# A change to a kernel

A Trainium2 kernel in raw Bass. Each change is traced through the code before it is run; then its result is given, and at the end why.

## The inputs

The reference program's inputs, by name, type and shape:

~~~text
x: float32 [3125, 128]
src: int32 [100000]
dst: int32 [100000]
edge_weight: float32 [100000]
edge_weight1: float32 [100000, 1]
L0_gnn_W1: float32 [128, 128]
L0_gnn_W2: float32 [128, 128]
L0_gnn_w_ih: float32 [384, 256]
L0_gnn_w_hh: float32 [384, 128]
L0_gnn_b_ih: float32 [384]
L0_gnn_b_hh: float32 [384]
L1_gnn_alpha_logits: float32 [4]
L2_gnn_Wq_w: float32 [128, 256]
L2_gnn_Wq_b: float32 [256]
L2_gnn_Wk_w: float32 [128, 256]
L2_gnn_Wk_b: float32 [256]
L2_gnn_Wo_w: float32 [1280, 128]
L2_gnn_Wo_b: float32 [128]
L3_gnn_msg_w1: float32 [257, 128]
L3_gnn_msg_b1: float32 [128]
L3_gnn_msg_w2: float32 [128, 128]
L3_gnn_msg_b2: float32 [128]
L3_gnn_upd_w1: float32 [256, 128]
L3_gnn_upd_b1: float32 [128]
L3_gnn_upd_w2: float32 [128, 128]
L3_gnn_upd_b2: float32 [128]
~~~

## The kernel

This version passes the check below. Parts that the changes do not touch are left out, as marked.

~~~python
import concourse.bass as bass
from concourse import mybir
from contextlib import ExitStack
F32 = mybir.dt.float32
F16 = mybir.dt.float16
BF16 = mybir.dt.bfloat16
I32 = mybir.dt.int32
I16 = mybir.dt.int16
ALU = mybir.AluOpType
ACT = mybir.ActivationFunctionType
AX = mybir.AxisListType
N = 3125
# ... lines 13 to 16 left out
WPB = 10
WIN = (12, 13)
NW = NB * WPB
# ... lines 20 to 37 left out
SLOTS = 4
CHUNKS = [(c, min(512, N - c)) for c in range(0, N, 512)]
GROUPS = [(g, min(4, NB - g)) for g in range(0, NB, 4)]
class Counter:
    def __init__(self, eng):
        self.eng = eng
        self.reg = eng.alloc_register()
        eng.reg_mov(self.reg, 0)
    def next(self):
        self.eng.reg_add(self.reg, self.reg, 1)
        return self.eng.snap(self.reg)
class Chain:
    def __init__(self, eng, sem):
        self.eng, self.sem, self.n = eng, sem, 0
# ... lines 52 to 85 left out
def half(tile, i):
    return tile[:].bitcast(BF16).rearrange("p (k two) -> p k two", two=2)[:, :, i]
def setup_phase(nc, g, dr, io):
    with Phase(nc, "setup") as ph:
# ... lines 90 to 133 left out
        def pair(k):
            return ps[:, 2 * k:2 * k + 2, :].rearrange("p a k -> p (a k)")[:, 0:NT]
        def place(k, c):
# ... lines 137 to 157 left out
        def _(pool):
# ... lines 159 to 181 left out
            pool.memset(g.spans[:], 0).then_inc(s_lim, 1)
            pool.memset(g.counts[:], 0).then_inc(s_lim, 1)
            pool.memset(half(g.one_w3, 1), 1.0)
# ... lines 185 to 190 left out
            for i, part in enumerate((half(g.w12, 1), half(g.w12, 0))):
# ... lines 192 to 194 left out
        def _(pe):
            pe.wait_ge(s_const, 3)
            def turned(i, a):
                for c in range(CT):
                    last = pe.transpose(place(i, c), a[:, c, :], g.ident[:])
# ... lines 200 to 204 left out
            for i in range(2):
# ... lines 206 to 208 left out
                for c in range(CT):
                    last = pe.matmul(place(0 if i else 3, c), ones[:], diag[:, i, c, :], start=True, stop=True)
# ... lines 211 to 219 left out
        def _(a):
            by_parts(a, g.x, io["x"].rearrange("(b p) d -> p b d", p=B), s_x)
            for i, out in enumerate((g.dst, src_t, w_t)):
                a.wait_ge(s_tr, i + 1)
                a.activation(out[:], pair(i), ACT.Copy).then_inc(s_out, 1)
            a.wait_ge(s_out, 3)
            a.activation(half(g.w12, 1), w_t[:], ACT.Copy).then_inc(s_cut, 1)
# ... lines 227 to 232 left out
            a.activation(half(g.w12, 0), w_t[:], ACT.Copy).then_inc(s_cut, 1)
# ... lines 234 to 236 left out
            a.activation(half(g.one_w3, 0), w_t[:], ACT.Copy)
            a.wait_ge(s_r, 1)
            for b in range(NB):
                a.activation(g.h[:, b, 0:D], g.x[:, b, :], ACT.Relu, bias=mr[:, b:b + 1], scale=r[:, b:b + 1])
        @block.vector
        def _(v):
# ... lines 243 to 263 left out
            for i in range(2):
                v.wait_ge(s_bc, i + 1)
                for k in range(2):
                    at = 2 * i + k
                    do(v.scalar_tensor_tensor(pt[at][:], pair(0 if i else 3), thr[:, at:at + 1], pid[:],
# ... lines 269 to 280 left out
            for k, (i, op) in enumerate(((1, ALU.min), (0, ALU.max))):
                v.tensor_reduce(g.ends[:, k, :], pair(0 if i else 3)[0:1, :].rearrange("a (n t) -> a n t", t=4), AX.X, op)
            v.wait_ge(s_row, 1)
            row = ps[0:1, 2, :]
            v.tensor_copy(g.spans[0:1, 2:2 + NW].rearrange("a (e q) -> a e q", q=2),
                          row[:, 0:2 * SPANS].rearrange("a (q e) -> a e q", q=2)[:, 0:NW // 2, :])
            v.tensor_copy(g.counts[0:1, 0:WPB // 2], row[:, COUNTS_AT:COUNTS_AT + WPB // 2])
            v.tensor_copy(g.counts[0:1, 8:8 + 144].rearrange("a (p i) -> a p i", i=12)[:, :, 0:WPB],
                          row[:, COUNTS_AT + WPB // 2:COUNTS_AT + NW // 2].rearrange("a (p i) -> a p i", i=WPB))
# ... lines 290 to 318 left out
        do(pool.tensor_scalar(ends[:], ends[:], ROUND, ROUND, ALU.add, ALU.subtract))
        do(pool.tensor_scalar(ends[:, 0, :], ends[:, 0, :], float(RANGE), 1.0, ALU.mult, ALU.add))
        do(pool.tensor_tensor(ends[:, 0, :], ends[:, 0, :], ends[:, 1, :], ALU.add))
        do(pool.tensor_copy(g.groups[:], ends[:, 0, :]))
    return run
class bias_rows:
    def __init__(self, g, io, w, ph, work):
        self.g, self.io, self.w = g, io, w
        n = g.bias_rows.shape[1]
        self.left = work[0:1, 0:n]
        parts = work[0:1, n:n + 3 * n // 2].bitcast(BF16)
        self.parts = [parts[:, i * n:(i + 1) * n] for i in range(3)]
        self.s_bin, self.s_bias, self.s_rows = ph.sem("bin"), ph.sem("bias"), ph.sem("bias_rows")
    def wait(self, eng):
        eng.wait_ge(self.s_rows, 48)
    def pool(self, pool):
        g, w, left = self.g, self.w, self.left
        rows = [self.io[name].rearrange("(a k) -> a k", a=1) for name in ("Wq_b", "Wk_b", "mb1")]
        for at, k, row in zip((BIAS_QK, BIAS_QK + HEADS * D, BIAS_MESSAGE, BIAS_EDGE), (HEADS * D, HEADS * D, D, D),
                              (*rows, self.io["mw1"][2 * D:2 * D + 1, :])):
            pool.dma_start(left[:, at:at + k], row).then_inc(self.s_bin, 16)
        do = Chain(pool, self.s_bias)
        do(pool.tensor_copy(left[:, 0:D], w.bih[0:1, 2 * D:3 * D]))
        do(pool.tensor_tensor(left[:, D:3 * D], w.bih[0:1, 0:2 * D], w.bhh[0:1, 0:2 * D], ALU.add))
        do(pool.tensor_copy(left[:, 3 * D:4 * D], w.bhh[0:1, 2 * D:3 * D]))
        pool.wait_ge(self.s_bin, 64)
        for i, part in enumerate(self.parts):
            do(pool.tensor_copy(part, left))
            if i < 2:
                do(pool.tensor_tensor(left, left, part, ALU.subtract))
            pool.dma_start(g.bias_rows[i:i + 1, :], part).then_inc(self.s_rows, 16)
        pool.wait_ge(self.s_rows, 48)
class Norm:
    SQUARES = 18
    SCALED = 10
    def __init__(self, ph, x, out):
        self.x, self.out = x, out
        self.xc = ph.sb("norm_xc", [B, NB, D])
        self.sq = ph.sb("norm_sq", [B, NB, D])
        self.m = ph.sb("norm_m", [B, NB])
        self.var = ph.sb("norm_var", [B, NB])
        self.r = ph.sb("norm_r", [B, NB])
        self.s_mean, self.s_var, self.s_v, self.s_sd, self.s_r, self.s_d = (
            ph.sem(n) for n in ("norm_mean", "norm_var", "norm_v", "norm_sd", "norm_r", "norm_d"))
        self.s_done = [ph.sem(f"norm{i}") for i in range(2)]
    def wait(self, eng):
        for sem in self.s_done:
            eng.wait_ge(sem, 1)
    def vector(self, v):
        x, xc, sq, m, var, r = self.x, self.xc, self.sq, self.m, self.var, self.r
        own = slice(self.SQUARES, NB)
        do = Chain(v, self.s_d)
        do(v.tensor_reduce(m[:], x[:], AX.X, ALU.add))
        v.tensor_scalar(m[:], m[:], -1.0 / D, None, ALU.mult).then_inc(self.s_mean, 1)
        v.wait_ge(self.s_mean, 1)
        do(v.tensor_tensor(xc[:], x[:], bc(m[:], D), ALU.add))
        do(v.tensor_tensor(sq[:, own, :], xc[:, own, :], xc[:, own, :], ALU.mult))
        do(v.tensor_reduce(var[:, own], sq[:, own, :], AX.X, ALU.add))
        v.wait_ge(self.s_var, 1)
        v.tensor_scalar(var[:], var[:], 1.0 / D, EPS, ALU.mult, ALU.add).then_inc(self.s_v, 1)
        v.wait_ge(self.s_sd, 1)
        v.reciprocal(r[:], var[:]).then_inc(self.s_r, 1)
        v.wait_ge(self.s_r, 1)
        for b in range(self.SCALED, NB):
            last = v.tensor_scalar(self.out[:, b, 0:D], xc[:, b, :], r[:, b:b + 1], 0.0, ALU.mult, ALU.max)
        last.then_inc(self.s_done[0], 1)
    def scalar(self, a):
        a.wait_ge(self.s_mean, 1)
        for b in range(self.SQUARES):
            last = a.activation(self.sq[:, b, :], self.x[:, b, :], ACT.Square, bias=self.m[:, b:b + 1],
                                accum_out=self.var[:, b:b + 1])
        last.then_inc(self.s_var, 1)
        a.wait_ge(self.s_v, 1)
        a.activation(self.var[:], self.var[:], ACT.Sqrt).then_inc(self.s_sd, 1)
        a.wait_ge(self.s_r, 1)
        for b in range(self.SCALED):
            last = a.activation(self.out[:, b, 0:D], self.xc[:, b, :], ACT.Relu, scale=self.r[:, b:b + 1])
        last.then_inc(self.s_done[1], 1)
class Spans:
    def __init__(self, eng, g):
# ... lines 399 to 417 stand in the diff
    def __init__(self, eng, g):
# ... lines 419 to 446 stand in the diff
        adj = [ph.sb(f"adj{i}", [128, NB, B]) for i in range(2)]
        cnt = [[ph.sb(f"cnt{i}{k}", [128, NB, B], BF16) for k in range(2)] for i in range(2)]
        adj_t = [ph.sb(f"adj_t{i}", [B, N]) for i in range(2)]
        rowsum = ph.sb("rowsum", [B, NB, NB])
        minus = ph.sb("minus", [128, 128], BF16)
        ps = ph.ps()
        s_free = [ph.sem(f"free{s}") for s in range(SLOTS)]
        s_lanes = [ph.sem(f"lanes{s}") for s in range(SLOTS)]
        s_keys = [ph.sem(f"keys{s}") for s in range(SLOTS)]
        s_scaled = [ph.sem(f"scaled{s}") for s in range(SLOTS)]
        s_opened = ph.sem("opened")
        s_weight = ph.sem("weight")
        s_high = ph.sem("high")
        s_rest = ph.sem("rest")
        s_low = ph.sem("low")
        s_tr = ph.sem("tr")
        s_moved = [ph.sem(f"moved{i}") for i in range(2)]
        s_n1 = ph.sem("n1")
        s_n1c = ph.sem("n1c")
        s_sum = ph.sem("sum")
        s_adjout = [ph.sem(f"adjout{i}") for i in range(2)]
        s_cntout = [ph.sem(f"cntout{i}") for i in range(2)]
        s_weights = ph.sem("weights")
        s_minus = ph.sem("minus")
        s_tick = ph.sem("tick")
        block = ph.ctx.enter_context(nc.Block())
        NG = len(GROUPS)
        MOVES = [[2, 6], [0, 1, 3, 4, 5]]
        OF = [len(m) for m in MOVES]
        N1_UP_TO = [0, 4, 7, 10, 13, 16, 19, 22, 25, 25]
        SUM_AT = (2, 4, 6, 8, 9)
        TR, N1 = 6, 7
        def weight_bank(j):
            return j % 2
        def count_bank(j, parity):
            return 2 + (j + 2 * (parity or 0)) % 4
        def in_psum(bank, j):
            return ps[:, bank, 0:KW[j % 2]].rearrange("p (k h) -> p h k", h=NB)
        def in_block(tile, j):
            at = (j // 2) * sum(WIN) + (j % 2) * WIN[0]
            return tile[:, :, at:at + WIN[j % 2]]
        def before(d, j, parity, back):
            if j >= back:
                return j - back, parity or 0, d
            return WPB + j - back, 1 - (parity or 0), d - 1
        def blocks(eng, block_of):
            block_of(0, None, 0)
            with eng.Fori(0, NB // 2) as pair:
                block_of(pair * 2 + 1, 1, pair)
                block_of(pair * 2 + 2, 0, pair)
        def move(eng, copy, f, parity, pair, part, i):
            b0, n = GROUPS[i]
            if i == MOVES[part][0]:
                eng.wait_ge(s_adjout[parity], pair * LANDED + 1)
            eng.wait_ge(s_tr, f * NG + (i + 1))
            copy(adj_t[parity][:, b0 * B:(b0 + n) * B], ps[0:B, TR, 0:n * B]).then_inc(s_moved[part], 1)
        @block.vector
        def _(v):
# ... lines 505 to 512 stand in the diff
                    v.tensor_scalar(keys[s][:, 0:KW[q] + q], g.key_id[:, 0:KW[q] + q], g.key[:, at],
                                    g.win_base[:, q, bass.ds(e, 1)], ALU.subtract, ALU.is_equal).then_inc(s_keys[s], 1)
                return tile
            def row_sums(f, parity, i):
                at = slice(5 * i, 5 * i + 5)
                last = v.tensor_reduce(rowsum[:, bass.ds(f, 1), at].rearrange("p a k -> p (a k)"),
                                       adj[parity][0:B, at, :], AX.X, ALU.add)
                if i == 4:
# ... lines 521 to 528 stand in the diff
                        if j in SUM_AT:
                            row_sums(d - 1, 1 - parity, SUM_AT.index(j))
            v.sem_inc(s_sum, 1)
            blocks(v, block_of)
            v.wait_ge(s_weight, NW)
            for i in range(5):
                row_sums(NB - 1, 0, i)
            for i in MOVES[0]:
                move(v, v.tensor_copy, NB - 1, 0, NB // 2, 0, i)
            v.wait_ge(s_sum, NB + 1)
            v.tensor_reduce(g.wsum_src[:], rowsum[:].rearrange("p f h -> p h f"), AX.X, ALU.add)
# ... lines 540 to 550 stand in the diff
                    a.wait_ge(s_cntout[parity], (pair + 1 - parity) * (2 * LANDED) + 1)
                    a.wait_ge(s_n1, d)
                    a.wait_ge(s_sum, d)
                a.activation(in_block(cnt[parity][0], j), in_psum(count_bank(j, parity), j), ACT.Copy,
                             accum_out=g.winsum[:, bass.ds(w, 1)]).then_inc(s_high, 1)
                a.activation(in_block(adj[parity], j), in_psum(weight_bank(j), j), ACT.Copy).then_inc(s_weight, 1)
            def low(w, j, parity):
                a.wait_ge(s_rest, w + 1)
                a.activation(in_block(cnt[parity][1], j), in_psum(count_bank(j, parity), j), ACT.Copy).then_inc(s_low, 1)
            def n1_out(f):
                a.wait_ge(s_n1, f + 2)
                a.activation(g.n1[:, bass.ds(f, 1), :].rearrange("p a k -> p (a k)"), ps[0:B, N1, 0:D + 1],
                             ACT.Copy).then_inc(s_n1c, 1)
            def copy(out, in_):
                return a.activation(out, in_, ACT.Copy)
# ... lines 566 to 572 stand in the diff
                    if j >= 2 or parity is not None:
                        low(w - 2, *before(d, j, parity, 2)[:2])
                    if parity is not None:
                        if 1 <= j <= NG and j - 1 in MOVES[1]:
                            move(a, copy, d - 1, 1 - parity, pair, 1, j - 1)
                        if j == WPB - 1:
                            n1_out(d - 1)
            a.sem_inc(s_n1c, 1)
            blocks(a, block_of)
            out_of_psum(NW - 1, WPB - 1, 0, None, None)
            for j in (WPB - 2, WPB - 1):
                low(NW - WPB + j, j, 0)
            for i in MOVES[1]:
                move(a, copy, NB - 1, 0, NB // 2, 1, i)
            n1_out(NB - 1)
        @block.tensor
        def _(pe):
# ... lines 590 to 597 stand in the diff
                    if first:
                        done.then_inc(s_opened, 1)
                    pe.matmul(ps[:, weight_bank(j), 0:KW[j % 2]], half(lanes[s], 0), keys[s][:, 0:KW[j % 2]],
                              start=first, stop=False, skip_group_check=True)
                    pe.wait_ge(s_scaled[s], n)
                    for i in range(2):
                        last = pe.matmul(ps[:, weight_bank(j), 0:KW[j % 2]], half(scaled[s], i),
                                         keys[s][:, 0:KW[j % 2]], start=False, stop=False, skip_group_check=True)
                    last.then_inc(s_free[s], 1)
                return tile
            def rest(w, j, parity):
                pe.wait_ge(s_high, w + 1)
                pe.matmul(in_psum(count_bank(j, parity), j), minus[:], in_block(cnt[parity][0], j), start=False, stop=True,
                          skip_group_check=True).then_inc(s_rest, 1)
            def transposed_group(f, parity, i):
                held = (i - 1) % NG
                part = 0 if held in MOVES[0] else 1
                nth = MOVES[part].index(held) + 1 if i else 0
                pe.wait_ge(s_moved[part], f * OF[part] + (nth + 1))
                b0, n = GROUPS[i]
                for k in range(n):
                    last = pe.transpose(ps[0:B, TR, k * B:(k + 1) * B], adj[parity][0:B, b0 + k, :],
                                        g.ident[0:B, 0:B])
                last.then_inc(s_tr, 1)
            def neighbours(f, parity, j):
                if j == 1:
                    pe.wait_ge(s_n1c, f + 1)
                for k in range(N1_UP_TO[j - 1], N1_UP_TO[j]):
                    last = pe.matmul(ps[0:B, N1, 0:D + 1], adj[parity][0:B, k, :], g.h[:, k, :], start=k == 0,
                                     stop=k == NB - 1)
                    if k == NB - 1:
                        last.then_inc(s_n1, 1)
            def finish(f, parity, j):
                if j == 1:
                    pe.wait_ge(s_weight, f * WPB + WPB)
                if 1 <= j <= NG:
                    transposed_group(f, parity, j - 1)
                if j >= 1:
                    neighbours(f, parity, j)
            def block_of(d, parity, pair):
                for j in range(WPB):
                    w = d * WPB + j
                    def before_first():
                        if j >= 2 or parity is not None:
                            pe.wait_ge(s_weight, w - 1)
                        if j >= 4 or parity is not None:
                            pe.wait_ge(s_low, w - 3)
                    def after_first():
                        if j >= 2 or parity is not None:
# ... lines 647 to 653 stand in the diff
            for part in range(2):
                pe.sem_inc(s_moved[part], 1)
            blocks(pe, block_of)
            pe.drain().then_inc(s_opened, 1)
            for j in (WPB - 2, WPB - 1):
                rest(NW - WPB + j, j, 0)
            for j in range(1, WPB):
                finish(NB - 1, 0, j)
        @block.sync
        def _(sp):
            load_gate_weights(sp, io, w, s_weights)
            for i in range(2):
                sp.sem_inc(s_adjout[i], 1)
                sp.sem_inc(s_cntout[i], 1)
            def out_of(d, parity):
                sp.wait_ge(s_high, sp.snap(d * WPB + WPB))
                sp.wait_ge(s_low, sp.snap(d * WPB + WPB))
                sp.sem_inc(s_tick, 1)
                for i in range(2):
                    by_parts(sp, dr.cnt[i, bass.ds(d, 1), :, :].rearrange("a p n -> p (a n)"),
                             cnt[parity][i][0:B].rearrange("p h k -> p (h k)"), s_cntout[parity])
                for part in range(2):
                    sp.wait_ge(s_moved[part], sp.snap(d * OF[part] + (OF[part] + 1)))
                    sp.sem_inc(s_tick, 1)
                by_parts(sp, dr.adj_t[bass.ds(d, 1), :, :].rearrange("a p n -> p (a n)"), adj_t[parity][:], s_adjout[parity])
            with sp.Fori(0, NB // 2) as pair:
                out_of(pair * 2, 0)
                out_of(pair * 2 + 1, 1)
            out_of(NB - 1, 0)
            for i in range(2):
                sp.wait_ge(s_cntout[i], (NB + 1 - i) // 2 * (2 * LANDED) + 1)
                sp.wait_ge(s_adjout[i], (NB + 1 - i) // 2 * LANDED + 1)
            sp.wait_ge(s_weights, 7 * 16)
class Obj:
    pass
def program(nc, io, out):
    ctx = ExitStack()
    Phase.used.clear()
    with ctx:
        def sb(name, shape, dt=F32):
            return ctx.enter_context(nc.sbuf_tensor(name, shape, dt))
        g, dr, w = Obj(), Obj(), Obj()
        dr.cnt = nc.dram_tensor("cnt_panels", (2, NB, B, N), BF16, kind="Internal").ap()
        dr.adj_t = nc.dram_tensor("adj_rows", (NB, B, N), F32, kind="Internal").ap()
        dr.dst_rows = nc.dram_tensor("dst_rows", (NT * 128,), I16, kind="Internal").ap()
        dr.ea_rows = nc.dram_tensor("ea_rows", (9, NT * 128), BF16, kind="Internal").ap()
        dr.table = nc.dram_tensor("src_table", (N, D), F32, kind="Internal").ap()
        g.x = sb("x", [B, NB, D])
        g.h = sb("h", [B, NB, D + 1])
        g.ident = sb("ident", [128, 128])
        g.dst = sb("dst", [128, NT])
        g.src_idx = sb("src_idx", [128, NT], I32)
        g.block_base = sb("block_base", [128, NB])
        g.groups = sb("groups", [1, NT // 4], I32)
        g.spans = sb("spans", [1, 260], I32)
        g.counts = sb("counts", [1, 160], I32)
        g.n1 = sb("n1", [B, NB, D + 1])
        g.wsum_src = sb("wsum_src", [B, NB])
        g.winsum = sb("winsum", [128, NW])
        g.deg = sb("deg", [B, NB])
        g.bias_rows = sb("bias_rows", [3, BIAS_EDGE + D], BF16)
        with ExitStack() as gates:
            def sb_gates(name, shape, dt=F32):
                return gates.enter_context(nc.sbuf_tensor(name, shape, dt))
            g.dst_raw = sb_gates("dst_raw", [128, CT, 128], I32)
            g.ea_raw = sb_gates("ea_raw", [128, CT, 128])
            w.sides = [sb_gates(f"w_side{i}", [D, D]) for i in range(2)]
            w.ih = sb_gates("w_ih", [128, 3, 2 * D])
            w.hh = sb_gates("w_hh", [128, 3, D])
            w.bih = sb_gates("w_bih", [3, 3 * D])
            w.bhh = sb_gates("w_bhh", [3, 3 * D])
            w.alpha = sb_gates("w_alpha", [B, 4])
            g.ends = sb_gates("ends", [1, 2, NT // 4])
            with ExitStack() as building:
                def sb_build(name, shape, dt=F32):
                    return building.enter_context(nc.sbuf_tensor(name, shape, dt))
                g.key_id = sb_build("key_id", [128, KEVEN], F16)
                g.key = sb_build("key", [128, NT])
                g.win_base = sb_build("win_base", [128, 2, NW // 2])
                g.lane = sb_build("lane", [128, NT])
                g.w12 = sb_build("w12", [128, NT])
# ... lines 735 to 751 left out
def propagation_phase(nc, g, dr, io, w, y):
    R, PER = 5, 5
# ... lines 754 to 766 left out
    with Phase(nc, "prop") as ph:
# ... lines 768 to 786 left out
        s_one = ph.sem("one")
# ... lines 788 to 949 left out
        def _(a):
            def copy(out, in_):
                return a.activation(out, in_, ACT.Copy)
# ... lines 953 to 955 left out
            for s in range(NB + 5):
# ... lines 957 to 979 left out
                if step == 4:
                    a.wait_ge(s_r, i + 1)
                    for b in range(PER * i, PER * i + PER):
                        last = a.activation(y[0:B, b, :], g.x[:, b, :], ACT.Relu, bias=mr[:, b:b + 1],
                                            scale=r[:, b:b + 1])
# ... lines 985 to 1053 left out
def query_key_phase(nc, g, io, a2):
    with Phase(nc, "qk") as ph:
# ... lines 1056 to 1071 left out
        s_one = ph.sem("one")
# ... lines 1073 to 1079 left out
        s_free = ph.sem("free")
# ... lines 1081 to 1085 left out
        pairs = [(b, min(2, NB - b)) for b in range(0, NB, 2)]
# ... lines 1087 to 1103 left out
        def _(pe):
# ... lines 1105 to 1112 left out
            def turn_queries(p):
                b0, n = pairs[p]
# ... lines 1115 to 1127 left out
            for b in range(NB):
                if b % 4 == 0:
                    moved(pe, b // 4)
                if b >= BANKS:
                    pe.wait_ge(s_free, b - BANKS + 1)
# ... lines 1133 to 1143 left out
            for p in range((NB - 4) // 2, len(pairs)):
                turn_queries(p)
        @block.scalar
        def _(a):
            norm.scalar(a)
            def move(k):
                b0, n = GROUPS[k]
                a.wait_ge(s_tr, k + 1)
                a.activation(h_t[:, b0 * B:(b0 + n) * B], ps[:, TB + k % 2, 0:n * B], ACT.Copy).then_inc(s_c[0], 1)
# ... lines 1153 to 1170 left out
        def _(v):
# ... lines 1172 to 1181 left out
            def move_queries(p):
                b0, n = pairs[p]
# ... lines 1184 to 1191 left out
            for b in range(NB):
# ... lines 1193 to 1198 left out
                for i, out in enumerate((q[:, b % RING, :], a2.ks[:, b, :])):
# ... lines 1200 to 1202 left out
                    last.then_inc(s_unit if i == 0 else s_free, 1)
                if b >= 6 and b % 2 == 0:
                    move_queries((b - 6) // 2)
            for p in range((NB - 5) // 2, len(pairs)):
                move_queries(p)
def orders_phase(nc, g, dr, io, a2, a3):
    K = ORDER
    W = HEADS * D
    R, BANKS, RING = 5, 4, 4
# ... lines 1212 to 1243 left out
    with Phase(nc, "orders") as ph:
# ... lines 1245 to 1333 left out
        def _(sp):
            nparts = sp.value_load(a2.nparts[0:1, 0:1], min_val=1, max_val=2)
            rounds = Counter(sp)
            with sp.Fori(0, K):
                with sp.Fori(0, NB // R) as s:
                    with sp.Fori(0, nparts) as q:
                        n = rounds.next()
                        for i in range(R):
# ... lines 1342 to 1346 left out
                            by_parts(sp, panel[i], dr.cnt[bass.ds(q, 1), bass.ds(s * R + i, 1), :, :]
# ... lines 1348 to 1355 left out
        def _(pe):
# ... lines 1357 to 1370 left out
            def first():
# ... lines 1372 to 1509 left out
            first()
# ... lines 1511 to 1536 left out
        def _(a):
            for i in range(CUTS + 2):
                if i < CUTS:
                    a.activation(x_in[0][:, cut(i), 0, D:W], g.h[:, cut(i), 0:D], ACT.Copy).then_inc(s_part[0], 1)
                for t in (range(2 * i, min(2 * i + 2, NG)) if i < 4 else ()):
# ... lines 1542 to 1545 left out
                    a.activation(t_t[t % 2][:, 0:n, :].rearrange("p a k -> p (a k)"), ps[:, AT + t % 2, 0:n * B], ACT.Copy,
                                 accum_out=by_block[:, 0, t:t + 1]).then_inc(s_tc, 1)
                if i == 3:
                    a.wait_ge(s_kv, 1)
                    a.activation(a2.kv[:], ps[:, KV, 0:HEADS * HW[0]], ACT.Copy).then_inc(s_kvc, 1)
                for p in (1, 2):
                    if 0 <= i - p < CUTS:
                        a.wait_ge(s_left[p - 1], i - p + 1)
                        a.activation(x_in[0][:, cut(i - p), p, D:W], rest_h[:, cut(i - p), :],
                                     ACT.Copy).then_inc(s_part[p], 1)
            def part(p, k, j, out, in_):
                a.activation(out, in_, ACT.Copy).then_inc(s_part[p], 1)
            def end_moved(e):
# ... lines 1559 to 1561 left out
                for i, at in enumerate(places(e)):
                    last = a.activation(h_t[:, at, :], ps[:, TR, i * B:(i + 1) * B], ACT.Copy)
                last.then_inc(s_htc, 1)
            def end_out(e):
# ... lines 1566 to 1568 left out
                a.activation(src[:, blocks(e), :], out[:, :, 0, :], ACT.Copy).then_inc(s_src, n)
                a.activation(a3.u0[:, ENDS[e][0] * B:(ENDS[e][-1] + 1) * B], ps[:, KV, 0:n * B], ACT.Copy)
                a.activation(a3.q_parts[:, blocks(e), 0, :], out[:, :, 1, :], ACT.Copy).then_inc(s_q[0], 1)
                a.wait_ge(s_ql, e + 1)
                for j, at in zip(ENDS[e], places(e)):
                    last = a.activation(a3.q_parts[:, j, 1, :], q_left[:, at, :], ACT.Copy)
                last.then_inc(s_q[1], 1)
            def end_norm(e):
# ... lines 1577 to 1587 left out
                for j, at in zip(ENDS[e], places(e)):
                    a.activation(h_ring[:, at, :], g.x[:, j, :], ACT.Relu, bias=mr[:, j:j + 1],
                                 scale=r[:, j:j + 1]).then_inc(s_h, 1)
            for s in range(max(end_at) + 1):
                if s in (END + 1, END + 2):
                    a.wait_ge(s_wt, s - END)
                    if s == END + 1:
                        last = a.activation(a3.mw2_t, ps[:, TR, 0:D], ACT.Copy)
                    else:
                        a.activation(a3.joined, ps[:, TR, 0:D], ACT.Copy)
                        last = a.activation(a3.bias, ps[0:B, TR, D:2 * D], ACT.Copy)
# ... lines 1599 to 1605 left out
                for k, n in turn_at[s]:
                    G = turned_to[k, n]
                    a.wait_ge(s_tr, G)
                    for i, j in enumerate(GROUPS_OF[k][n]):
                        for h in range(HEADS):
                            last = a.activation(t_t[G % 2][:, 2 * i + h, :],
                                                ps[:, TR, (2 * i + h) * B:(2 * i + h + 1) * B], ACT.Copy,
                                                accum_out=by_block[:, h, j:j + 1])
                    last.then_inc(s_tc, 1)
                for i, (k, j) in enumerate(attn_at[s]):
# ... lines 1616 to 1627 left out
                    for h in range(HEADS):
                        at = slice(h * D, (h + 1) * D)
                        last = a.activation(tr[G % RING][:, at], ps[0:B, AT, i * W + h * HW[k]:i * W + h * HW[k] + D],
                                            ACT.Copy, scale=a2.rden[:, j * HEADS + h:j * HEADS + h + 1])
# ... lines 1632 to 1659 left out
                if s in last_turn:
                    k = last_turn[s]
                    a.wait_ge(s_kv, k + 2)
                    a.activation(kvt[:] if k == K - 2 else a2.kv[:, 0:W], ps[:, KV, 0:W], ACT.Copy).then_inc(s_kvc, 1)
# ... lines 1664 to 1854 left out
class Blocks:
    def __init__(self, eng, g):
        self.eng, self.g = eng, g
# ... lines 1858 to 1862 left out
    def advance(self, r):
        for c, n in zip(self.cur, self.nxt):
            self.eng.reg_mov(c, n)
        self.eng.load(self.nxt, self.g.groups[0:1, bass.ds(r * SLOTS + 2 * SLOTS, SLOTS)])
    def each(self, s, ahead, body):
# ... lines 1868 to 1870 left out
        lo = self.eng.snap(self.now[0], min_val=0, max_val=NB - 1)
        end = self.eng.snap(self.now[1], min_val=1, max_val=NB)
        with self.eng.Fori(lo, end) as d:
            body(d)
def edge_phase(nc, g, dr, a3):
# ... lines 1876 to 1878 left out
    with Phase(nc, "edge") as ph:
# ... lines 1880 to 1895 left out
        s_free = [ph.sem(f"free{s}") for s in range(SLOTS)]
# ... lines 1897 to 1905 left out
        def _(sp):
            dst = dr.dst_rows.rearrange("(r s k) -> r s k", s=SLOTS, k=W)
            ea = dr.ea_rows.rearrange("i (r s k) -> i r s k", s=SLOTS, k=W)
            with sp.Fori(0, ROUNDS) as r:
                for s in range(SLOTS):
                    sp.wait_ge(s_pre[s], sp.snap(r + 1))
                    sp.sem_inc(s_tick, 1)
                    sp.dma_start(dst_row[s][:], dst[bass.ds(r, 1), s, :].to_broadcast([B, W])).then_inc(s_dst[s], 16)
                    sp.dma_start(ea_row[s][:], ea[:, bass.ds(r, 1), s, :].rearrange("i a k -> i (a k)")
                                 ).then_inc(s_ea[s], 16)
        @block.gpsimd
        def _(pool):
# ... lines 1918 to 1922 left out
            for r in range(ROUNDS):
                for s in range(SLOTS):
                    pool.wait_ge(s_pre[s], r + 1)
                    for i in range(GT):
                        t = (r * SLOTS + s) * GT + i
                        pool.indirect_dma_start(rows[s][:, i, :], None, dr.table,
                                                bass.IndirectOffsetOnAxis(ap=g.src_idx[:, t:t + 1], axis=0)
                                                ).then_inc(s_rows[s], 16)
        @block.vector
        def _(v):
            blocks = Blocks(v, g)
            made = [Counter(v) for s in range(SLOTS)]
            added = Counter(v)
            before = v.alloc_register(name="block_before")
            v.reg_mov(before, 0)
            def side(n):
                return v.snap(n & 1, min_val=0, max_val=1)
            def add_sums(n):
                v.wait_ge(s_sum, n + 1)
                v.wait_ge(s_added, n)
                at = a3.agg_t[:, bass.ds(v.snap(before, min_val=0, max_val=NB - 1) * B, B)]
                v.tensor_tensor(at, at, ps[:, bass.ds(side(n + 1) + SUMS, 1), 0:B].rearrange("p a k -> p (a k)"),
                                ALU.add).then_inc(s_added, 1)
            def turned(r, s, ahead):
                v.wait_ge(s_dst[s], r * 16 + 16)
                def one(d):
                    n = made[s].next()
                    v.wait_ge(s_free[s], n)
                    v.tensor_scalar(hot_t[s][:], dst_row[s][:], g.block_base[0:B, bass.ds(d, 1)], lane[0:B, :],
                                    ALU.add, ALU.is_equal).then_inc(s_hot_t[s], 1)
                blocks.each(s, ahead, one)
            def sums(r, s):
                def one(d):
                    n = added.next()
                    v.wait_ge(s_sum, n)
                    v.scalar_tensor_tensor(hot[:, bass.ds(side(n), 1), :].rearrange("p a (t k) -> p (a t) k", k=B), bc(g.dst[:, bass.ds(r * (SLOTS * GT) + s * GT, GT)], B),
                                           g.block_base[:, bass.ds(d, 1)],
                                           lane_id[:].unsqueeze(1).to_broadcast([128, GT, B]),
                                           ALU.add, ALU.is_equal).then_inc(s_hot, 1)
                    add_sums(n)
                    v.reg_mov(before, d)
                blocks.each(s, False, one)
# ... lines 1965 to 1979 left out
            add_sums(added.next())
        @block.tensor
        def _(pe):
            blocks = Blocks(pe, g)
            used = [Counter(pe) for s in range(SLOTS)]
            summed = Counter(pe)
            pe.sem_inc(s_sum, 2)
            for s in range(SLOTS):
                pe.sem_inc(s_free[s], 1)
# ... lines 1989 to 1993 left out
            def inputs(r, s, ahead):
# ... lines 1995 to 1999 left out
                def one(d):
                    n = used[s].next()
                    pe.wait_ge(s_hot_t[s], n)
                    for i in range(GT):
                        for p in range(3):
                            last = pe.matmul(ps[:, s, i * 128:(i + 1) * 128], hot_t[s][:, i * 128:(i + 1) * 128],
                                             a3.q_parts[:, bass.ds(d, 1), p, :].rearrange("p a k -> p (a k)"),
                                             start=False, stop=False, skip_group_check=True)
                    last.then_inc(s_free[s], 1)
                blocks.each(s, ahead, one)
# ... lines 2010 to 2013 left out
            def sums(r, s):
                keep_on(2)
                pe.wait_ge(s_act[s], r + 2)
                def one(d):
                    n = summed.next()
                    here = pe.snap(n & 1, min_val=0, max_val=1)
                    bank = ps[:, bass.ds(here + SUMS, 1), 0:B].rearrange("p a k -> p (a k)")
                    pe.wait_ge(s_hot, n)
                    pe.wait_ge(s_added, n)
                    for i in range(GT):
                        last = pe.matmul(bank, act[s][:, i, :],
                                         hot[:, bass.ds(here, 1), i * B:(i + 1) * B].rearrange("p a k -> p (a k)"),
                                         start=i == 0, stop=i == GT - 1)
                    last.then_inc(s_sum, 1)
                blocks.each(s, False, one)
# ... lines 2029 to 2047 left out
def update_phase(nc, g, a3, out):
    with Phase(nc, "upd") as ph:
# ... lines 2050 to 2067 left out
        def _(pe):
            def first(k):
# ... lines 2070 to 2074 left out
            first(0)
            for k, (b0, n) in enumerate(GROUPS):
                if k + 1 < NG:
                    first(k + 1)
# ... lines 2079 to 2183 left out
~~~

## The check

Each version is built for the chip and then run in the instruction-level simulator with its race detector on. The run must end, and the outputs must be finite and agree with the reference within bounds. A version can fail by a data race, a semaphore race, a deadlock, NaN or inf, wrong values, a read of memory that it has not written, or a refusal by the build. The simulator fills memory that was never written with NaN and refuses most reads of bytes that still belong to an earlier tile.

## Change 1, to the kernel above

~~~diff
--- before.py
+++ after.py
@@ -399,19 +399,19 @@
         self.eng, self.g = eng, g
         self.regs = [eng.alloc_register(name=f"span{i}") for i in range(4)]
         self.now = [eng.alloc_register(name=f"span_now{k}") for k in range(2)]
-        self.pairs = Counter(eng)
+        self.pairs = [Counter(eng) for side in range(2)]
         eng.load(self.regs, g.spans[0:1, 0:4])
-    def tiles(self, d, j, parity, w, one):
+    def tiles(self, d, j, parity, one):
         i = (j if parity else j + 2) % 4
         both = self.eng.snap(self.regs[i], min_val=0, max_val=NT * RANGE)
         self.eng.reg_mov(self.now[0], both >> RANGE_BITS)
         self.eng.reg_mov(self.now[1], (both >> RANGE_BITS) + ((both + 1) & (RANGE - 2)) + 1)
         lo, end = (self.eng.snap(r, min_val=0, max_val=NT - 2) for r in self.now)
-        one(0, lo, w + 1)
+        one(0, lo, d * (WPB // 2) + (j // 2 + 1))
         if i == 3:
             self.eng.load(self.regs, self.g.spans[0:1, bass.ds(d * WPB + (j + 3), 4)])
         with self.eng.Fori(lo + 1, end, 2) as t:
-            n = self.pairs.next()
+            n = self.pairs[j % 2].next()
             one(1, t, n)
             one(2, t + 1, n)
 class Counts:
@@ -419,28 +419,28 @@
         self.eng, self.g = eng, g
         self.regs = [eng.alloc_register(name=f"count{i}") for i in range(4)]
         self.now = eng.alloc_register(name="count_now")
-        self.pairs = Counter(eng)
+        self.pairs = [Counter(eng) for side in range(2)]
         eng.load(self.regs, g.counts[0:1, 0:4])
-    def tiles(self, j, parity, pair, w, one, before_first, after_first):
+    def tiles(self, d, j, parity, pair, one, before_first, after_first):
         turn = j if parity in (None, 1) else j + WPB
         both = self.eng.snap(self.regs[turn // 2 % 4], min_val=0, max_val=NT * RANGE)
         n = both & (RANGE - 1) if turn % 2 else both >> RANGE_BITS
         self.eng.reg_mov(self.now, (n + 1) >> 1)
         pairs = self.eng.snap(self.now, min_val=1, max_val=NT)
         before_first()
-        one(0, w + 1)
+        one(0, d * (WPB // 2) + (j // 2 + 1))
         if parity is None and turn in (7, 9):
             self.eng.load(self.regs, self.g.counts[0:1, 4:8] if turn == 7 else self.g.counts[0:1, 8:12])
         elif parity is not None and turn in (7, 15, 19):
             self.eng.load(self.regs, self.g.counts[0:1, bass.ds(pair * 12 + {7: 12, 15: 16, 19: 20}[turn], 4)])
         after_first()
         with self.eng.Fori(0, pairs):
-            n = self.pairs.next()
+            n = self.pairs[j % 2].next()
             one(1, n)
             one(2, n)
 def build_phase(nc, g, dr, io, w):
     with Phase(nc, "build") as ph:
-        SLOTS = 3
+        SLOTS = 6
         lanes = [ph.sb(f"lanes{s}", [128, 128]) for s in range(SLOTS)]
         scaled = [ph.sb(f"scaled{s}", [128, 128]) for s in range(SLOTS)]
         keys = [ph.sb(f"keys{s}", [128, KEVEN], BF16) for s in range(SLOTS)]
@@ -505,8 +505,9 @@
             spans = Spans(v, g)
             v.tensor_scalar(minus[:], g.ident[:], -1.0, None, ALU.mult).then_inc(s_minus, 1)
             def one(q, e):
-                def tile(s, t, n):
+                def tile(place, t, n):
                     at = bass.ds(t, 1)
+                    s = 3 * q + place
                     v.wait_ge(s_free[s], n)
                     v.tensor_scalar(lanes[s][:], g.key_id[:, 0:128], g.lane[:, at], g.one_w3[:, at],
                                     ALU.is_equal, ALU.mult).then_inc(s_lanes[s], 1)
@@ -521,8 +522,8 @@
                     last.then_inc(s_sum, 1)
             def block_of(d, parity, pair):
                 for j in range(WPB):
-                    w, e = d * WPB + j, d * (WPB // 2) + j // 2
-                    spans.tiles(d, j, parity, w, one(j % 2, e))
+                    e = d * (WPB // 2) + j // 2
+                    spans.tiles(d, j, parity, one(j % 2, e))
                     if parity is not None:
                         if 1 <= j <= NG and j - 1 in MOVES[0]:
                             move(v, v.tensor_copy, d - 1, 1 - parity, pair, 0, j - 1)
@@ -540,11 +541,14 @@
         @block.scalar
         def _(a):
             spans = Spans(a, g)
-            def tile(s, t, n):
-                a.wait_ge(s_lanes[s], n)
-                a.wait_ge(s_free[s], n)
-                a.activation(scaled[s][:], half(lanes[s], 1), ACT.Copy,
-                             scale=g.w12[:, bass.ds(t, 1)]).then_inc(s_scaled[s], 1)
+            def one(q):
+                def tile(place, t, n):
+                    s = 3 * q + place
+                    a.wait_ge(s_lanes[s], n)
+                    a.wait_ge(s_free[s], n)
+                    a.activation(scaled[s][:], half(lanes[s], 1), ACT.Copy,
+                                 scale=g.w12[:, bass.ds(t, 1)]).then_inc(s_scaled[s], 1)
+                return tile
             def out_of_psum(w, j, parity, d, pair):
                 a.wait_ge(s_opened, w + 2)
                 if j == 0 and d is not None:
@@ -566,7 +570,7 @@
             def block_of(d, parity, pair):
                 for j in range(WPB):
                     w = d * WPB + j
-                    spans.tiles(d, j, parity, w, tile)
+                    spans.tiles(d, j, parity, one(j % 2))
                     if j or parity is not None:
                         jb, pb, db = before(d, j, parity, 1)
                         out_of_psum(w - 1, jb, pb, db if parity is not None else None, pair)
@@ -590,8 +594,8 @@
             counts = Counts(pe, g)
             pe.wait_ge(s_minus, 1)
             def one(j, parity):
-                def tile(s, n):
-                    first = s == 0
+                def tile(place, n):
+                    s, first = 3 * (j % 2) + place, place == 0
                     pe.wait_ge(s_keys[s], n)
                     done = pe.matmul(ps[:, count_bank(j, parity), 0:KW[j % 2]], half(lanes[s], 1), keys[s][:, 0:KW[j % 2]],
                                      start=first, stop=False, skip_group_check=True)
@@ -647,7 +651,7 @@
                             rest(w - 2, *before(d, j, parity, 2)[:2])
                         if parity is not None:
                             finish(d - 1, 1 - parity, j)
-                    counts.tiles(j, parity, pair, w, one(j, parity), before_first, after_first)
+                    counts.tiles(d, j, parity, pair, one(j, parity), before_first, after_first)
             pe.sem_inc(s_n1, 1)
             for s in range(SLOTS):
                 pe.sem_inc(s_free[s], 1)
~~~

### Trace

1. The hunks in order.
- `Spans`: `self.pairs` becomes two `Counter`s, picked by `j % 2`; the count for place 0 changes from `w + 1` to `d * (WPB // 2) + (j // 2 + 1)`; one more register on VectorE and ScalarE.
- `Counts`: the same on TensorE; `tiles` takes `d` and drops `w`.
- `SLOTS = 3` becomes 6: six `lanes`, `scaled`, `keys` tiles and six each of `s_free`, `s_lanes`, `s_keys`, `s_scaled`.
- Vector `tile`: `s = 3 * q + place`.
- Vector `block_of`: `w` dropped from the loop.
- Scalar `tile` wrapped in `one(q)`, same `s`.
- Scalar `block_of`: passes `one(j % 2)`.
- Tensor `tile`: `s = 3 * (j % 2) + place`, `first = place == 0`.
- Tensor `block_of`: new argument order.

2. Count for place 0. Window `w = d*10 + j` uses slot 0 for even `j` and slot 3 for odd `j`, each five times per block. For d=0, j=0: slot 0, n=1. j=1: slot 3, n=1. j=2: slot 0, n=2. j=9: slot 3, n=5. d=1, j=0: slot 0, n=6. For d=12, j=5: slot 3, n=63, which matches 60 earlier uses in full blocks plus j=1, 3, 5. `N1_UP_TO` ends at 25 and `N = 3125`, so NB=25. The last window is d=24, j=9: slot 3, n=125. The value equals the use number of the slot, and all three engines compute the same expression.

3. Counts for places 1 and 2. Even windows count on `pairs[0]` for slots 1 and 2. Odd windows count on `pairs[1]` for slots 4 and 5. Do the engines make the same number of trips per window? Vector and Scalar run `Fori(lo + 1, end, 2)` with `end = lo + ((both + 1) & (RANGE - 2)) + 1`. Tensor runs `Fori(0, pairs)` with `(n + 1) >> 1`. Neither bound changes. Since `WPB = 10` is even, `j % 2` equals `w % 2`. Could the trips agree only in running total? With three slots every use carried one window's data through `keys[s][:, 0:KW[j % 2]]` into that window's banks, so use k had to fall in the same window on every engine. Splitting by window parity therefore gives equal numbers on all three. Example: with 2, 3, 1 pairs in windows 0, 1, 2, slots 1 and 2 see n=1, 2, then 3; slots 4 and 5 see 1, 2, 3.

4. Priming of `s_free`. `for s in range(SLOTS): pe.sem_inc(s_free[s], 1)` sits inside `build_phase` and reads the local 6, so slots 3 to 5 start at 1 as well. Use n waits `v.wait_ge(s_free[s], n)`, met by the priming plus n−1 increments from `last.then_inc(s_free[s], 1)`. First use of slot 3: the wait for 1 passes on the priming.

5. Slot hazards. Vector writes `lanes[s]` and `keys[s]` after `s_free[s] >= n`, which is the last matmul of use n−1. The Trainium skill, "TensorE: Matmul & The Clock Gate", states that matmuls start and end in program order, so that increment covers the earlier matmuls that read `lanes` and `keys`. Is Scalar's read of `half(lanes[s], 1)` also finished? The `last` matmul follows `pe.wait_ge(s_scaled[s], n)`, which fires when the activation completes, so yes. Scalar writes `scaled[s]` after `a.wait_ge(s_free[s], n)` and reads after `s_lanes[s] >= n`. Tensor reads `keys` and `lanes` after `s_keys[s] >= n`, as before, per slot.

6. Can a wait be met by the wrong increment? `s_lanes[s]` and `s_keys[s]` reach n+1 only after `s_free[s] >= n+1`. That needs Tensor past its waits at n, and Scalar past its wait at n through `s_scaled`. `s_free[s]` reaches n+1 only after Vector and Scalar have passed their waits at n. Each value has one producer in one order.

7. Did slot reuse carry an ordering that is now lost? Before, Vector and Scalar at the first tile of window w knew Tensor had ended the first tile of w−1. Now the slot's own count shows only w−2.
- Scalar `out_of_psum(w - 1, ...)`: `a.wait_ge(s_opened, w + 2)` needs the first matmul of the following window. That matmul ends after every matmul of the window being read, in both banks. `s_opened` still increments once per window, under `place == 0`.
- `low`: `s_rest`. Writes to `cnt`: `s_cntout`, `s_high` consumers, unchanged.
- Scalar writes `adj[parity]` at j=0 after `s_n1 >= d` and `s_sum >= d`. With the priming of 1, `s_n1 >= d` means `neighbours` of block d−2 is done, and its transposes precede it on TensorE.
- `move`: `s_adjout`, `s_tr`.
- Vector `row_sums(d - 1, 1 - parity, ...)` reads `adj`, written by Scalar. The wait before it, lines near 526 to 528, falls between the hunk and the listing and is not printed. The printed chain gives the order regardless. The first call is at j=2, after `s_free[0] >= n`, that is Tensor's first tile of window d·10. `before_first` there waits `s_weight >= w − 1`, covering windows up to d·10−2. The final window d·10−1 is covered by `pe.wait_ge(s_weight, f * WPB + WPB)` in `finish` at j=1, reached by Vector only through tiles after it. At j=2 Vector has also run the pair tiles of window j=2 on slots 1 and 2. If that window has two or more pairs, the chain tightens. With one pair it reaches only the last pair of window j=0.

8. That last case needs care. `in_block` writes `tile[:, :, at:at + WIN]`, so every row group of `adj` holds columns from window 9 of block d−1. In the old code `s_free[0] >= w + 1` at j=2 meant the first tile of j=1. That tile waited `s_weight >= d·10`, which covers all ten windows of block d−1. So the old chain did close this read, and the new chain covers one window fewer when j=2 runs a single pair. With two pairs, the second use of slot 1 waits on Tensor in window j=2, which closes it. The indentation of `if j in SUM_AT:` at the depth of `if 1 <= j <= NG` leaves room for a wait in the unprinted lines. The epilogue has an explicit `v.wait_ge(s_weight, NW)` before `row_sums`, which shows the read was treated as needing its own wait. The hunk at 521 covers eight old lines ending at `move(v, ...)`, which is line 528, so nothing lies unprinted: `if j in SUM_AT:` follows directly. Step 7 is corrected: no wait precedes `row_sums` in the loop.

9. The remaining chain at j=2. `MOVES[0] = [2, 6]` gives Vector moves at j=3 and j=7, none before j=2. Window j=1's tiles use slots 3 to 5. A second pair there waits on `s_free[4]` from Tensor's first pair of j=1, which comes after `before_first` (`s_weight >= d·10`). So two pairs in either j=1 or j=2 close the read. It stays open only when both run at most one pair. `g.groups` of `NT // 4`, `CT` and `pair(k)` spanning two banks put NT between 513 and 1024 tiles over 250 windows, about 2 to 4 tiles each. One pair covers up to 3 tiles, and `min_val=1` admits it. Over 24 blocks, two neighbouring one-pair windows are likely, though this depends on the data.

10. In that case Vector's `tensor_reduce` of `adj[1 - parity][0:B, 0:5, :]` is unordered with Scalar's `activation(in_block(adj[parity], 9), ...)`. Scalar issues that write after its tiles of window d·10. Vector's waits see only Tensor in window d·10, which depends on `s_scaled` increments issued before that write.

11. Space and registers. Three more `lanes` and `scaled` add 3 KiB per partition, plus three `keys`. The total cannot be formed. Twelve semaphores and one register per engine are added.

12. Weighing. Slot counts, priming and operands hold, so no deadlock or semaphore race is expected. The riskiest access is `row_sums` at j=2, whose order against the last `adj` write rested on the reuse of slot 0 every window. It survives only where a neighbouring window has two pairs. The forecast is a data race on `adj`, conditional on the tile counts.

Verdict before the run: it fails with a data race (chance of passing: 30 in 100).

### Result

The version failed with a data race.

~~~text
RaceCondition: Single-core race (core 0)
READ(build_adj0) without proper synchronization with prior op WRITE(build_adj0) which is Activation instruction #1146, but this READ is only synchronized with Activation instructions through #1144.
Prior Instruction I-3240 : ACT Activation out=[dt.float32@build_adj0_set+112:[[3125, 128], [125, 25], [1, 13]]] in=[dt.float32@build_ps_set+512:[[4096, 128], [1, 25], [25, 13]], 0, 1, 0] func=ActivationFunctionType.Copy  update:S[build_weight]++1
Current Instruction I-1217 : DVE TensorReduce out=[dt.float32@build_rowsum_set:R[DVE_tmp_1222][[625, 125], [1, 5]]] in=[dt.float32@build_adj0_set:[[3125, 125], [125, 5], [1, 125]]] op=AluOpType.add axis=AxisListType.X 
~~~

## Trying a fix

Steps 8 to 10 found it. The READ of `build_adj0` at offset 0 is `row_sums` with i = 0, at j = 2; Activation #1146 writes columns 112 to 124, window 9. Vector is synchronized only through #1144, so it must wait for `s_weight` to reach `d * WPB`.

~~~diff
--- before.py
+++ after.py
@@ -529,4 +529,6 @@
                             move(v, v.tensor_copy, d - 1, 1 - parity, pair, 0, j - 1)
                         if j in SUM_AT:
+                            if j == SUM_AT[0]:
+                                v.wait_ge(s_weight, d * WPB)
                             row_sums(d - 1, 1 - parity, SUM_AT.index(j))
             v.sem_inc(s_sum, 1)
~~~

Window `d * WPB - 1` raises `s_weight` to `d * WPB`, so the wait covers every `adj` write of block d−1, for this and the later sums. Vector has by then issued its tiles through j = 2, and Scalar needs only the first tile of j = 0, so no cycle forms. Scalar alone increments `s_weight`, in order. The remaining risk is another order lost with the shared slots and hidden by this race; the printed waits show none. Chance of passing: 90 in 100.

The patched version passed the check.

The patched version passed, which confirms the wait on `s_weight`; it was not run on a chip. It cures the fault: `d * WPB` counts exactly that write. VectorE may stand at j = 2 until ScalarE's copy ends; the six slots stay. A wait inside `row_sums` would also do.

"Scalar needs only the first tile of j = 0" is false: the copy follows all of ScalarE's tiles of that window. No cycle forms, since VectorE has already issued them.

## Why change 1 failed

The rule comes from the Trainium skill, "Trainium Architecture — The Big Picture": engines synchronize only through semaphores. `row_sums` had no wait of its own in the loop. Before the change, slot 0 was reused in every window, so `v.wait_ge(s_free[s], n)` at j=2 reached TensorE's first tile of j=1, behind `pe.wait_ge(s_weight, w - 1)`.

On a chip. By the same rule a chip could sum stale columns 112 to 124 into `rowsum` and `g.wsum_src` (not run).

The trace in hindsight. The forecast of a data race was right. Step 8 decided it: the old slot-0 wait implied `s_weight >= d·10`, the new one only d·10−1. Step 10 named the pair that the message reports.

Step 7 was false twice. "is not printed": no such wait exists, since `if j in SUM_AT:` follows `move(v, ...)` directly. "The printed chain gives the order regardless": it misses window d·10−1 when j=1 and j=2 each run one pair. Step 8 corrected both, after its own "leaves room for a wait in the unprinted lines", which was false for the same reason; step 9 added that a second pair in j=1 also closes the read.

Step 9 guessed `NT` at 513 to 1024 from left-out constants. The result settles its doubt about the data: in some odd block d neither window ran a second pair. The trace named no second fault, and the patched version showed none.

To carry over. When a change adds buffer slots so that an engine can run further ahead, list every read and write on that engine that has no wait of its own. Recount which producer increment the slot-free wait still implies at the smallest trip counts.
